# A change to a kernel

A Trainium2 kernel in Tile. Each change is traced through the code before it is run; then its result is given, and at the end why.

## The inputs

From the reference program:

~~~python
kernel_name = 'mk_conv_preact_d4_conv_nhwc96_2ac7f2'
~~~

The reference program's inputs, by name, type and shape:

~~~text
x: float32 [8, 64, 64, 96]
L0_conv_in_proj_w: float32 [384, 96]
L0_conv_conv_w: float32 [192, 1, 3, 3]
L0_conv_conv_b: float32 [192]
L0_conv_x_proj_weight: float32 [4, 38, 192]
L0_conv_dt_projs_weight: float32 [4, 192, 6]
L0_conv_dt_projs_bias: float32 [4, 192]
L0_conv_A_logs: float32 [768, 16]
L0_conv_Ds: float32 [768]
L0_conv_ln_gamma: float32 [192]
L0_conv_ln_beta: float32 [192]
L0_conv_out_proj_w: float32 [96, 192]
L1_conv_in_proj_w: float32 [384, 96]
L1_conv_conv_w: float32 [192, 1, 3, 3]
L1_conv_conv_b: float32 [192]
L1_conv_x_proj_w: float32 [4, 38, 192]
L1_conv_A_logs: float32 [4, 6]
L1_conv_Ds: float32 [4, 6, 32]
L1_conv_dt_bias: float32 [4, 6]
L1_conv_ln_w: float32 [192]
L1_conv_ln_b: float32 [192]
L1_conv_out_proj_w: float32 [96, 192]
L2_conv_in_proj_w: float32 [384, 96]
L2_conv_conv_w: float32 [192, 1, 3, 3]
L2_conv_conv_b: float32 [192]
L2_conv_x_proj_weight: float32 [4, 38, 192]
L2_conv_dt_projs_weight: float32 [4, 192, 6]
L2_conv_dt_projs_bias: float32 [4, 192]
L2_conv_A_logs: float32 [768, 16]
L2_conv_Ds: float32 [768]
L2_conv_out_norm_w: float32 [192]
L2_conv_out_norm_b: float32 [192]
L2_conv_out_proj_w: float32 [96, 192]
L3_conv_W1: float32 [384, 96]
L3_conv_b1: float32 [384]
L3_conv_W2: float32 [96, 384]
L3_conv_b2: float32 [96]
L3_conv_coef: float32 [384, 3]
~~~

## The kernel

This version passes the check below. Parts that the changes do not touch are left out, as marked.

~~~python
from contextlib import ExitStack
import numpy as np
import concourse.bass as bass
import concourse.tile as tile
from concourse import mybir
from concourse._compat import with_exitstack
F32 = mybir.dt.float32
AF = mybir.ActivationFunctionType
ALU = mybir.AluOpType
PSUM = bass.MemoryType.PSUM
DRAM = bass.MemoryType.DRAM
H = W = 64
L = H * W
DM = 96
NST = 16
RK = 6
XR = RK + 2 * NST
K = 4
LC = 512
NCH = L // LC
PARTS = (-2, -1, 0, 1, 3, 4)
NCG = 6
NSG = 4
Q = 128
NQ = L // Q
HID = 384
C_IN = 0
C_XP = C_IN + 384
C_OUT = C_XP + K * 2 * XR
C_CW = C_OUT + 192
C_CB = C_CW + 18
C_D = C_CB + 2
C_G = C_D + 8
# ... lines 34 to 39 stand in the diff
K_TF = K_ID + 128
K_TB = K_TF + 128
K_UF = K_TB + 128
K_UB = K_UF + 128
# ... lines 44 to 50 stand in the diff
    tc: tile.TileContext,
    x: bass.AP,
    w0: bass.AP,
    dt0: bass.AP,
    dx0: bass.AP,
    a0: bass.AP,
    w1: bass.AP,
    r1: bass.AP,
    w2: bass.AP,
    dt2: bass.AP,
    dx2: bass.AP,
# ... lines 62 to 64 left out
    b3: bass.AP,
    consts: bass.AP,
    out: bass.AP,
):
    nc = tc.nc
    batch = x.shape[0]
    wp = ctx.enter_context(tc.tile_pool(name="weights", bufs=1))
    def resident(name, src, shape):
        t = wp.tile(shape, F32, name=name)
        nc.sync.dma_start(t, src)
        return t
    cst = resident("cst", consts, [128, K_ALL])
    w0s = resident("w0s", w0, [DM, C_ALL])
    a0s = resident("a0s", a0, [128, K * 24])
    w1s = resident("w1s", w1, [DM, C_ALL])
    r1s = resident("r1s", r1.partition_broadcast(128), [128, 48])
    w2s = resident("w2s", w2, [DM, C_ALL])
# ... lines 82 to 88 stand in the diff
    tris = (cst[:, K_TF : K_TF + 128], cst[:, K_TB : K_TB + 128])
    past = (cst[:, K_UF : K_UF + 128], cst[:, K_UB : K_UB + 128])
# ... lines 91 to 100 stand in the diff
        nc.scalar.activation(a, a, AF.Exp)
        nc.vector.tensor_scalar_mul(a, a, -1.0)
    def skip_sum(name, w):
        d = wp.tile([DM, 2], F32, name=name)
        nc.vector.tensor_add(d, w[:, C_D : C_D + 2], w[:, C_D + 2 : C_D + 4])
        nc.vector.tensor_add(d, d, w[:, C_D + 4 : C_D + 6])
        nc.vector.tensor_add(d, d, w[:, C_D + 6 : C_D + 8])
        return d
    dsum = (skip_sum("d0", w0s), skip_sum("d1", w1s), skip_sum("d2", w2s))
    w2t = w3bs[:, : 3 * DM].rearrange("p (m c) -> p m c", m=3)
    b1 = w3bs[:, 3 * DM : 3 * DM + 3]
    coef = w3bs[:, 3 * DM + 3 : 3 * DM + 12].rearrange("p (m j) -> p m j", m=3)
    lin = wp.tile([128, 3], F32, name="lin")
    nc.vector.tensor_mul(lin, coef[:, :, 2], b1)
    nc.vector.tensor_add(lin, lin, coef[:, :, 1])
    b2 = wp.tile([128, DM], F32, name="b2")
    with (
        tc.tile_pool(name="setup", bufs=2) as sp,
        tc.tile_pool(name="setup_ps", bufs=1, space=PSUM) as pp,
    ):
        wdts = []
        for i, (dtw, dtx) in enumerate(((dt0, dx0), (dt2, dx2))):
            left = sp.tile([RK, K * 192], F32, name="left")
            nc.sync.dma_start(left, dtx)
            right = sp.tile([RK, K * 192], F32, name="right")
            nc.sync.dma_start(right, dtw)
            wdt = wp.tile([DM, K, 2, 192], F32, name=f"wdt{i}")
            for k in range(K):
                pw = pp.tile([DM, 2, 192], F32, name="pw", bufs=2)
                for hf in range(2):
                    nc.tensor.matmul(
                        pw[:, hf, :],
                        left[:, k * 192 + hf * 96 : k * 192 + hf * 96 + 96],
                        right[:, k * 192 : k * 192 + 192],
                        start=True,
                        stop=True,
# ... lines 137 to 142 stand in the diff
            nc.vector.tensor_scalar_mul(c0, ones, coef[:, m, 0:1])
            nc.tensor.matmul(pb, c0, w2t[:, m, :], start=(m == 0), stop=(m == 2))
        nc.vector.tensor_add(b2, pb, b3s)
    xp = ctx.enter_context(tc.tile_pool(name="residual", bufs=1, space=DRAM))
    def group_norm(sp, pp, xs, tag):
        stats = sp.tile([DM, 8, 6], F32, name="stats")
        for j in range(8):
            nc.vector.bn_stats(stats[:, j, :], xs[:, j * 512 : (j + 1) * 512])
        mv = sp.tile([DM, 2], F32, name="mv")
        nc.vector.bn_aggr(mv, stats)
        pm = pp.tile([DM, 512], F32, name="pm", tag=tag)
        nc.tensor.matmul(pm[:, 0:1], group, mv[:, 0:1], start=True, stop=True)
        sb = sp.tile([DM, 2], F32, name="sb")
        dev = sp.tile([DM, 1], F32, name="dev")
# ... lines 157 to 162 left out
        nc.scalar.activation(dev, pv[:, 0:1], AF.Sqrt, bias=eps[:DM])
        nc.vector.reciprocal(sb[:, 0:1], dev)
        nc.vector.scalar_tensor_tensor(
            sb[:, 1:2], sb[:, 1:2], -1.0, sb[:, 0:1], ALU.mult, ALU.mult
        )
        return sb
    def load(pool, xd):
        xs = pool.tile([DM, L], F32, name="xs", bufs=1)
        for j in range(4):
            s = slice(j * 1024, (j + 1) * 1024)
            nc.sync.dma_start(xs[:, s], xd[:, s])
        return xs
    def front(sp, xd, w, u):
        with (
            tc.tile_pool(name="front", bufs=2) as fp,
            tc.tile_pool(name="front_ps", bufs=4, space=PSUM) as pp,
        ):
            xs = load(fp, xd)
            sb = group_norm(sp, pp, xs, "pf")
# ... lines 182 to 187 left out
            for j in range(8):
                xn = fp.tile([DM, 512], F32, name="xn")
                nc.gpsimd.tensor_scalar(
                    xn, xs[:, j * 512 : (j + 1) * 512], sb[:, 0:1], sb[:, 1:2], ALU.mult, ALU.add
                )
                for hf in range(2):
# ... lines 194 to 197 left out
                    nc.scalar.copy(
# ... lines 199 to 201 left out
            for hf in range(2):
                acc = u[:, hf, :].rearrange("p (r c) -> p r c", c=64)
                for tap in range(9):
                    src = padv[:, hf, tap // 3 : tap // 3 + 64, tap % 3 : tap % 3 + 64]
                    cw = w[:, C_CW + hf * 9 + tap : C_CW + hf * 9 + tap + 1]
                    if tap == 0:
                        nc.vector.tensor_scalar_mul(acc, src, cw)
                    else:
                        nc.vector.scalar_tensor_tensor(acc, src, cw, acc, ALU.mult, ALU.add)
                nc.scalar.activation(
                    u[:, hf, :], u[:, hf, :], AF.Silu, bias=w[:, C_CB + hf : C_CB + hf + 1]
                )
        return sb
    def back(xd, w, sb, y):
        with (
            tc.tile_pool(name="back", bufs=2) as bp,
            tc.tile_pool(name="back_ps", bufs=2, space=PSUM) as pp,
        ):
            xs = load(bp, xd)
            for j in range(8):
                s = slice(j * 512, (j + 1) * 512)
# ... lines 223 to 233 left out
                nc.scalar.activation(rs, pv, AF.Sqrt, bias=eps[:DM])
                nc.vector.reciprocal(rs, rs)
                for hf in range(2):
                    nc.vector.scalar_tensor_tensor(
                        y[:, hf, s], y[:, hf, s], w[:, C_G + hf : C_G + hf + 1], rs, ALU.mult, ALU.mult
                    )
            for j in range(8):
                s = slice(j * 512, (j + 1) * 512)
                xn = bp.tile([DM, 512], F32, name="xn")
                nc.gpsimd.tensor_scalar(
                    xn, xs[:, s], sb[:, 0:1], sb[:, 1:2], ALU.mult, ALU.add
                )
                sz = bp.tile([DM, 2, 512], F32, name="sz")
                for hf in range(2):
# ... lines 248 to 252 left out
                    nc.vector.scalar_tensor_tensor(
# ... lines 254 to 257 left out
                        ALU.add,
                        ALU.mult,
# ... lines 260 to 270 left out
                nc.sync.dma_start(xd[:, s], xs[:, s])
    def view(t, wh, at, n):
        if not wh:
            return t[:, at : at + n]
        return t.rearrange("p (h w) -> p w h", w=64)[:, at // 64 : (at + n) // 64, :]
    def cut(t, wh):
        return t.rearrange("p (w h) -> p w h", h=64) if wh else t
    def selective_scan(w, wdt, a, u, y):
        xproj = w[:, C_XP : C_XP + K * 2 * XR].rearrange("p (k j r) -> p k j r", k=K, j=2)
# ... lines 280 to 287 left out
        with (
            tc.tile_pool(name="dram", bufs=2, space=DRAM) as dp,
            tc.tile_pool(name="chunk", bufs=2) as cp,
            tc.tile_pool(name="soft", bufs=1) as tp,
            tc.tile_pool(name="scan", bufs=3) as gp,
            tc.tile_pool(name="state", bufs=2) as stp,
            tc.tile_pool(name="p_misc", bufs=1, space=PSUM) as pmp,
            tc.tile_pool(name="p_du", bufs=1, space=PSUM) as pup,
            tc.tile_pool(name="p_da", bufs=3, space=PSUM) as pap,
            tc.tile_pool(name="p_y", bufs=1, space=PSUM) as pyp,
            tc.manual_schedule(),
        ):
            made = {}
            def prepare(i):
                k, c = steps[i]
                wh, at = k % 2 == 1, c * LC
                uv = [view(u[:, hf, :], wh, at, LC) for hf in range(2)]
                m = made[i] = {}
                pb = pmp.tile([128, 2, LC], F32, name="pb", tag="misc")
# ... lines 307 to 315 left out
                bcs = tp.tile([32, LC], F32, name="bcs")
                nc.scalar.copy(bcs, pb[:32, 0, :])
                bcd = dp.tile([32, LC], F32, name="bcd")
# ... lines 319 to 330 left out
                m["bc"] = bc = cp.tile([128, 2 * NSG, LC], F32, name="bc")
                src = bcd.rearrange("(j n) l -> n j l", n=4)
# ... lines 333 to 338 left out
                for hf in range(2):
                    bias = w[:, C_DTB + 2 * k + hf : C_DTB + 2 * k + hf + 1]
# ... lines 341 to 343 left out
                def repeat(hf):
                    nc.sync.dma_start(dd[hf * 96 : hf * 96 + 96], delta[:, hf, :])
                    dx = cp.tile([128, 3, LC], F32, name="dx", bufs=3)
                    src = dd[hf * 96 : hf * 96 + 96].rearrange("(q c) l -> c q l", c=32)
                    for n in range(4):
                        nc.sync.dma_start(dx[32 * n : 32 * n + 32], src)
                    m["dx"].append(dx)
                repeat(0)
                yield
                m["du"] = du = tp.tile([DM, 2, LC], F32, name="du")
                for hf in range(2):
                    nc.gpsimd.tensor_mul(
                        cut(du[:, hf, :], wh), cut(delta[:, hf, :], wh), uv[hf]
# ... lines 357 to 359 left out
                m["du2"] = du2 = cp.tile([128, 2, LC], F32, name="du2")
                for n in range(4):
                    nc.sync.dma_start(du2[32 * n : 32 * n + 32], dud)
                yield
                repeat(1)
            def spread(t):
                m, hf = made[t // units], t % units // NSG
                m["pu"] = pu = pup.tile([128, 2, LC], F32, name="pu")
                for q in range(2):
                    rows = slice(32 * q, 32 * q + 32)
                    nc.tensor.matmul(
                        pu[:, q, :], sel[rows, :], m["du"][rows, hf, :], start=True, stop=True
                    )
            def decays(t):
                m, (k, _) = made[t // units], steps[t // units]
                hf, g = t % units // NSG, t % NSG
                m["da", t] = []
                for q in range(3):
                    da = pap.tile([128, LC], F32, name="da")
                    at = 3 * hf + q
                    nc.scalar.activation(
                        da, m["dx"][hf][:, q, :], AF.Exp, scale=av4[:, k, at, g : g + 1]
                    )
                    m["da", t].append(da)
            def with_b(t):
                m, g = made[t // units], t % NSG
                db = gp.tile([128, 2, LC], F32, name="db", bufs=2)
                nc.vector.tensor_mul(
                    db, m["pu"], m["bc"][:, g : g + 1, :].to_broadcast([128, 2, LC])
                )
                m["db", t] = db
            def with_b2(t):
                m, hf, g = made[t // units], t % units // NSG, t % NSG
                db = gp.tile([128, LC], F32, name="db2")
                nc.gpsimd.tensor_mul(db, m["du2"][:, hf, :], m["bc"][:, g, :])
                m["db2", t] = db
            def total_y(t):
                m, hf, g = made[t // units], t % units // NSG, t % NSG
                hc = m.pop(("hc", t))
                if g == 0:
                    sums.append((pyp.tile([DM, LC], F32, name="py"), hf, steps[t // units]))
                for q in range(3):
                    nc.tensor.matmul(
                        sums[-1][0][32 * q : 32 * q + 32, :],
# ... lines 404 to 408 left out
            def add_y():
                py, hf, (k, c) = sums.pop(0)
                yv = view(y[:, hf, :], k % 2 == 1, c * LC, LC)
                nc.vector.tensor_add(yv, yv, cut(py, k % 2 == 1))
            parts = {}
            for i in range(len(steps)):
                for n, at in enumerate(PARTS):
                    parts.setdefault(units * (i - 1) + at, []).append(i)
            going = {}
            def prepare_parts(t):
                for i in parts.get(t, ()):
                    if i not in going:
                        going[i] = prepare(i)
                    next(going[i], None)
# ... lines 423 to 425 left out
            decays(0)
# ... lines 427 to 429 left out
            state = None
            sums = []
            for t in range(total):
# ... lines 433 to 438 left out
                last = 0 if rev else LC - 1
                way = slice(None, None, -1) if rev else slice(None)
                if j == 0:
                    before, state = state, stp.tile([128, 3 * units], F32, name="state")
                if t + 1 < total:
                    decays(t + 1)
# ... lines 445 to 448 left out
                das, db, db2 = m.pop(("da", t)), m.pop(("db", t)), m.pop(("db2", t))
                for q in range(3):
                    at = 3 * j + q
                    init = 0.0 if first else before[:, at : at + 1]
                    nc.vector.tensor_tensor_scan(
# ... lines 454 to 457 left out
                        ALU.mult,
                        ALU.add,
                    )
                nc.scalar.copy(state[:, 3 * j : 3 * j + 3], h[:, :, last])
                if t > NSG and g == 1:
                    add_y()
                hc = gp.tile([128, 3, LC], F32, name="hc", bufs=2)
                nc.gpsimd.tensor_mul(
                    hc, h, m["bc"][:, NSG + g : NSG + g + 1, :].to_broadcast([128, 3, LC])
                )
                if t + 2 < total:
                    with_b2(t + 2)
                if t > 0:
                    total_y(t - 1)
                m["hc", t] = hc
                prepare_parts(t)
            total_y(total - 1)
# ... lines 475 to 650 stand in the diff
            sb = front(lp, xd, w, u)
            y = lp.tile([DM, 2, L], F32, name="y")
            for hf in range(2):
                nc.gpsimd.tensor_scalar_mul(y[:, hf, :], u[:, hf, :], d[:, hf : hf + 1])
            scan(u, y)
            back(xd, w, sb, y)
    def spectral_layer(xd, dst):
        with tc.tile_pool(name="spec", bufs=1) as lp, tc.tile_pool(name="spec2", bufs=2) as sp:
            xs = load(lp, xd)
            xn = lp.tile([DM, L], F32, name="xn")
            xt = lp.tile([64, 64, DM], F32, name="xt", tag="turn")
            x1 = lp.tile([64, 128, DM], F32, name="x1")
            g = lp.tile([128, 128, DM], F32, name="g")
            with tc.tile_pool(name="ps0", bufs=4, space=PSUM) as pp:
                sb = group_norm(lp, pp, xs, "t")
                for j in range(8):
                    s = slice(j * 512, (j + 1) * 512)
                    nc.gpsimd.tensor_scalar(
                        xn[:, s], xs[:, s], sb[:, 0:1], sb[:, 1:2], ALU.mult, ALU.add
                    )
                for h0 in range(0, 64, 4):
                    pt = pp.tile([64, 4, DM], F32, name="pt", tag="t")
                    for i in range(4):
                        nc.tensor.transpose(
                            pt[:, i, :], xn[:, (h0 + i) * 64 : (h0 + i) * 64 + 64], ident[:DM, :DM]
                        )
                    nc.vector.tensor_copy(xt[:, h0 : h0 + 4, :], pt)
                for c0 in range(0, DM, 4):
                    pt = pp.tile([64, 4, 128], F32, name="pt", tag="t")
                    for i in range(4):
                        nc.tensor.matmul(pt[:, i, :], xt[:, :, c0 + i], up, start=True, stop=True)
                    dv = x1[:, :, c0 : c0 + 4].rearrange("p w c -> p c w")
                    if c0 % 8:
                        nc.scalar.copy(dv, pt)
                    else:
                        nc.vector.tensor_copy(dv, pt)
            with (
                tc.tile_pool(name="ps1", bufs=2, space=PSUM) as pp,
                tc.tile_pool(name="ps3", bufs=3, space=PSUM) as ph,
            ):
                for w0_ in range(0, 128, 4):
# ... lines 692 to 694 left out
                    x2 = sp.tile([DM, 4 * 128], F32, name="x2")
                    nc.scalar.copy(x2, p2.rearrange("p a b -> p (a b)"))
                    f = sp.tile([128, 3, 4 * 128], F32, name="f")
                    for m in range(3):
# ... lines 699 to 702 left out
                        nc.scalar.activation(
# ... lines 704 to 706 left out
                            scale=coef[:, m, 2:3],
                            bias=lin[:, m : m + 1],
                        )
                        nc.vector.scalar_tensor_tensor(
                            f[:, m, :], p3, b1[:, m : m + 1], f[:, m, :], ALU.add, ALU.mult
# ... lines 712 to 722 left out
                    nc.vector.tensor_add(
                        g[:, w0_ : w0_ + 4, :], p4, b2.unsqueeze(1).to_broadcast([128, 4, DM])
                    )
            with tc.tile_pool(name="ps2", bufs=3, space=PSUM) as pp:
                g2 = lp.tile([128, 64, DM], F32, name="g2", tag="turn")
                for c0 in range(0, DM, 8):
# ... lines 729 to 732 left out
                    if c0 % 16:
                        nc.scalar.copy(dv, p5)
                    else:
                        nc.vector.tensor_copy(dv, p5)
                for h0 in range(0, 64, 4):
# ... lines 738 to 740 left out
                    for i in range(4):
                        nc.tensor.transpose(
                            p7[:, i, :], xs[:, (h0 + i) * 64 : (h0 + i) * 64 + 64], ident[:DM, :DM]
                        )
                    res = sp.tile([64, 4, DM], F32, name="res")
                    nc.scalar.copy(res, p7)
                    nc.vector.tensor_add(res, res, p6)
                    nc.sync.dma_start(dst[:, h0 : h0 + 4, :], res)
    for b in range(batch):
        xd = xp.tile([DM, L], F32, name="xd")
        with (
            tc.tile_pool(name="load", bufs=1) as lp,
            tc.tile_pool(name="load_ps", bufs=2, space=PSUM) as pp,
        ):
            src = x[b : b + 1].rearrange("b h w c -> (b h w) c")
            src = src.rearrange("(t p) c -> p t c", p=128)
            tok = lp.tile([128, 32, DM], F32, name="tok")
            for j in range(4):
                eng = nc.sync if j % 2 == 0 else nc.scalar
                eng.dma_start(tok[:, j * 8 : j * 8 + 8, :], src[:, j * 8 : j * 8 + 8, :])
            for j in range(8):
                pt = pp.tile([DM, 4, 128], F32, name="pt")
                for i in range(4):
                    nc.tensor.transpose(pt[:, i, :], tok[:, 4 * j + i, :], ident)
                xs = lp.tile([DM, 512], F32, name="xs", bufs=2)
                nc.vector.tensor_copy(xs, pt.rearrange("p a b -> p (a b)"))
                nc.sync.dma_start(xd[:, j * 512 : (j + 1) * 512], xs)
        mamba_layer(xd, w0s, dsum[0], lambda u, y: selective_scan(w0s, wdts[0], a0s, u, y))
        mamba_layer(xd, w1s, dsum[1], lambda u, y: chunked_scan(w1s, u, y))
        mamba_layer(xd, w2s, dsum[2], lambda u, y: selective_scan(w2s, wdts[1], a2s, u, y))
        dst = out[b : b + 1].rearrange("b h w c -> (b h) w c").rearrange("h w c -> w h c")
        spectral_layer(xd, dst)
def _constants():
    c = np.zeros((128, K_ALL), np.float64)
    m = np.arange(128)
    r, s = m[:, None], m[None, :]
    c[:DM, K_SEL : K_SEL + 128] = r[:DM] % 32 == s % 32
    c[:, K_RED : K_RED + 32] = r % 32 == s[:, :32]
    c[:, K_ID : K_ID + 128] = r == s
    c[:, K_TF : K_TF + 128] = r <= s
# ... lines 781 to 786 stand in the diff
    keep_dn = np.where(f < 32, 1.0, np.where(f == 32, 0.5, 0.0))
    wave = np.cos(2 * np.pi * (m[:, None, None] * (m[None, :, None] - m[None, None, :]) % 128) / 128)
    low_up = np.einsum("k,kij->ij", keep_up, wave) / 128
    low_dn = np.einsum("k,kij->ij", keep_dn, wave) / 128
    c[:64, K_UP : K_UP + 128] = 2 * low_up[:, ::2].T
    c[:, K_DN : K_DN + 64] = low_dn[::2, :].T
    return c.astype(np.float32)
def _halves(v):
    v = np.asarray(v)
    lead = v.shape[:-1]
    v = v.reshape(*lead, 2, DM)
    return np.moveaxis(v, -1, 0).reshape(DM, -1)
def _pack(in_proj, conv_w, conv_b, x_proj, ds, gamma, beta, out_proj, dt_bias=None):
    xproj = np.asarray(x_proj).reshape(K, XR, 2, DM).transpose(3, 0, 2, 1).reshape(DM, -1)
    conv = np.asarray(conv_w).reshape(2, DM, 9).transpose(1, 0, 2).reshape(DM, -1)
    parts = [
        np.asarray(in_proj).T,
        xproj,
        np.asarray(out_proj).reshape(DM, 2, DM).transpose(2, 1, 0).reshape(DM, -1),
        conv,
        _halves(conv_b),
        _halves(np.asarray(ds).reshape(K, 192)),
        _halves(gamma),
        _halves(beta),
        np.zeros((DM, 8), np.float32) if dt_bias is None else _halves(dt_bias),
    ]
    return np.ascontiguousarray(np.concatenate(parts, axis=1))
def _arrays(inputs):
    i = {k: np.asarray(v) for k, v in inputs.items()}
    def selective(p, gamma, beta):
# ... lines 817 to 827 left out
        dtw = np.ascontiguousarray(i[p + "dt_projs_weight"].transpose(2, 0, 1).reshape(RK, K * 192))
        dtx = np.ascontiguousarray(
            i[p + "x_proj_weight"][:, :RK].transpose(1, 0, 2).reshape(RK, K * 192)
        )
        a = i[p + "A_logs"].reshape(K, NCG, 32, NSG, 4).transpose(4, 2, 0, 1, 3)
        return w, dtw, dtx, np.ascontiguousarray(a.reshape(128, K * 24))
# ... lines 834 to 846 left out
    r1 = np.concatenate([i[p + "dt_bias"].reshape(-1), i[p + "A_logs"].reshape(-1)])
    p = "L3_conv_"
    w3b = np.concatenate(
# ... lines 850 to 856 left out
    return {
# ... lines 858 to 868 left out
        "w3a": np.ascontiguousarray(i[p + "W1"].T),
        "w3b": np.ascontiguousarray(w3b),
        "b3": i[p + "b2"],
        "consts": _constants(),
    }
def kernel(**inputs):
# ... lines 875 to 878 left out
    for name, a in _arrays(inputs).items():
        a = np.ascontiguousarray(a)
        arrays[f"in_{name}_dram"] = a
        args.append(
            nc.dram_tensor(
# ... lines 884 to 886 left out
    shape = np.asarray(inputs["x"]).shape
    args.append(nc.dram_tensor("out_0_dram", shape, F32, kind="ExternalOutput").ap())
# ... lines 889 to 892 left out
~~~

## The check

Each version is built for the chip and then run in the instruction-level simulator with its race detector on. The run must end, and the outputs must be finite and agree with the reference within bounds. A version can fail by a data race, a semaphore race, a deadlock, NaN or inf, wrong values, a read of memory that it has not written, or a refusal by the build. The simulator fills memory that was never written with NaN and refuses most reads of bytes that still belong to an earlier tile. Tile gives a tile its slot at its first write; tiles of one tag take their slots in the order in which the code first writes them, while other ready work may be reordered; a deadlock over slots is found when the kernel is built. The race detector takes semaphore waits and drains, with what follows from them, as order. Queue order serves between TensorE's matmuls and transposes, except in the row-tile case below; on another engine it does not order a compute instruction's write after an earlier compute instruction's read, whatever the distance. It also counts as data races, when nothing orders them, two engines on one PSUM bank and 32-partition quadrant, reads included; two matmuls from different row tiles of one tiling mode into one bank and quadrant; and two Pool instructions in which different Q7 cores both read or both write the same 16 partitions, the cores being counted from each operand's start partition. A wait on an engine's compute instruction covers its earlier compute instructions. Most reads of SBUF or PSUM bytes last written under another tensor's name are refused, padding included.

## Change 1, to the kernel above

~~~diff
--- before.py
+++ after.py
@@ -34,6 +34,7 @@
 C_B = C_G + 2
 C_DTB = C_B + 2
 C_ALL = C_DTB + 8
+LWC = 6 * RK + 2
 K_SEL = 0
 K_RED = K_SEL + 128
 K_ID = K_RED + 32
@@ -44,7 +45,11 @@
 K_GRP = K_UB + 128
 K_UP = K_GRP + 96
 K_DN = K_UP + 128
-K_ALL = K_DN + 64
+K_LW = K_DN + 64
+K_DIA = K_LW + 2 * LWC
+K_S6 = K_DIA + 6
+K_BLK = K_S6 + 4 * 96
+K_ALL = K_BLK + 192
 @with_exitstack
 def tile_vision_stack(
     ctx: ExitStack,
@@ -82,7 +87,6 @@
     a2s = resident("a2s", a2, [128, K * 24])
     w3as = resident("w3as", w3a, [DM, HID])
     w3bs = resident("w3bs", w3b, [128, 3 * DM + 12])
-    b3s = resident("b3s", b3.partition_broadcast(128), [128, DM])
     sel = cst[:DM, K_SEL:K_RED]
     red = cst[:, K_RED:K_ID]
     ident = cst[:, K_ID : K_ID + 128]
@@ -91,10 +95,12 @@
     group = cst[:DM, K_GRP : K_GRP + 96]
     up = cst[:64, K_UP : K_UP + 128]
     down = cst[:, K_DN : K_DN + 64]
+    lw_fixed = cst[:, K_LW : K_LW + 2 * LWC].rearrange("p (i r) -> p i r", i=2)
+    heads = cst[:, K_DIA : K_DIA + RK]
+    sel6 = cst[:, K_S6 : K_S6 + 4 * 96].rearrange("p (j m) -> p j m", j=4)
+    block = cst[:DM, K_BLK : K_BLK + 192]
     eps = wp.tile([128, 1], F32, name="eps")
     nc.vector.memset(eps, 1e-5)
-    ones = wp.tile([128, 128], F32, name="ones")
-    nc.vector.memset(ones, 1.0)
     avg = wp.tile([DM, DM], F32, name="avg")
     nc.vector.memset(avg, 1.0 / 192)
     for a in (a0s, a2s, r1s[:, 24:48]):
@@ -137,6 +143,10 @@
                     )
                 nc.vector.tensor_copy(wdt[:, k, :, :], pw)
             wdts.append(wdt)
+        ones = sp.tile([128, 128], F32, name="ones", bufs=1)
+        nc.vector.memset(ones, 1.0)
+        b3s = sp.tile([128, DM], F32, name="b3s", bufs=1)
+        nc.sync.dma_start(b3s, b3.partition_broadcast(128))
         pb = pp.tile([128, DM], F32, name="pb")
         for m in range(3):
             c0 = sp.tile([128, 128], F32, name="c0")
@@ -475,176 +485,298 @@
             add_y()
     def chunked_scan(w, u, y):
         xproj = w[:, C_XP : C_XP + K * 2 * XR].rearrange("p (k j r) -> p k j r", k=K, j=2)
-        for o in range(2):
-            with (
-                tc.tile_pool(name="order", bufs=1) as op,
-                tc.tile_pool(name="chunk1", bufs=2) as cp,
-                tc.tile_pool(name="state1", bufs=3) as stp,
-            ):
-                xt = op.tile([128, NQ, 192], F32, name="xt")
-                xd = op.tile([128, NQ, 2, XR], F32, name="xd")
-                dt = op.tile([128, NQ, 2, RK], F32, name="dt")
-                dt_a = op.tile([128, NQ, 2, RK], F32, name="dt_a")
-                e_cum = op.tile([128, NQ, 2, RK], F32, name="e_cum")
-                d_end = op.tile([128, NQ, 2, RK], F32, name="d_end")
-                e_all = op.tile([128, NQ, 2, RK], F32, name="e_all")
-                t1 = op.tile([128, NQ, 2, RK], F32, name="t1")
-                with (
-                    tc.tile_pool(name="pt", bufs=2, space=PSUM) as ptp,
-                    tc.tile_pool(name="px", bufs=2, space=PSUM) as pxp,
-                    tc.tile_pool(name="pc", bufs=1, space=PSUM) as pcp,
-                ):
-                    for c in range(NQ):
-                        if o == 0:
-                            uv = [u[:, hf, c * Q : (c + 1) * Q] for hf in range(2)]
-                        else:
-                            uc = cp.tile([DM, 2, Q], F32, name="uc")
-                            for hf in range(2):
-                                nc.gpsimd.tensor_copy(
-                                    cut(uc[:, hf, :], True), view(u[:, hf, :], True, c * Q, Q)
-                                )
-                            uv = [uc[:, hf, :] for hf in range(2)]
-                        pt = ptp.tile([128, 192], F32, name="pt")
-                        for hf in range(2):
-                            nc.tensor.transpose(
-                                pt[:, hf * 96 : hf * 96 + 96], uv[hf], ident[:DM, :DM]
-                            )
-                        nc.scalar.copy(xt[:, c, :], pt)
-                        if c % 4 == 0:
-                            px = pxp.tile([128, 4, 2, XR], F32, name="px")
-                        for hf in range(2):
+        yr = y.rearrange("p j (h w) -> p j w h", w=64)
+        with tc.tile_pool(name="both", bufs=1) as bo, tc.tile_pool(name="bcd", bufs=1, space=DRAM) as bdp:
+            lw = bo.tile([128, 2, NQ, LWC], F32, name="lw")
+            for i in range(2):
+                (nc.gpsimd.tensor_copy if i else nc.vector.tensor_copy)(
+                    lw[:, i, :, :], lw_fixed[:, i : i + 1, :].to_broadcast([128, NQ, LWC])
+                )
+            bts = [bo.tile([DM, 4 * Q], F32, name=f"bt{n}") for n in range(2)]
+            for bt in bts:
+                nc.gpsimd.memset(bt, 0.0)
+            bcds = [bdp.tile([32, L], F32, name=f"bcd{k}") for k in range(K)]
+            for o in range(2):
+                with tc.tile_pool(name="order", bufs=1) as op:
+                    chunked_order(o, xproj, u, y, yr, lw, bts, bcds, op)
+    def chunked_order(o, xproj, u, y, yr, lw, bts, bcds, op):
+        xt = op.tile([128, NQ, 192], F32, name="xt")
+        xd = op.tile([128, NQ, 2, RK + NST], F32, name="xd")
+        dt = op.tile([128, NQ, 2, RK], F32, name="dt")
+        d_end = op.tile([128, NQ, 2, RK], F32, name="d_end")
+        with (
+            tc.tile_pool(name="turn", bufs=2) as cp,
+            tc.tile_pool(name="pt", bufs=2, space=PSUM) as ptp,
+            tc.tile_pool(name="px", bufs=2, space=PSUM) as pxp,
+            tc.tile_pool(name="pc", bufs=2, space=PSUM) as pcp,
+            tc.tile_pool(name="pr", bufs=2, space=PSUM) as prp,
+        ):
+            for j in range(2):
+                for i in range(2):
+                    k = o + 2 * i
+                    pr = prp.tile([128, 4 * Q], F32, name="pr")
+                    for hf in range(2):
+                        for g in range(4):
                             nc.tensor.matmul(
-                                px[:, c % 4, :, :],
-                                uv[hf],
-                                xproj[:, o::2, hf, :],
+                                pr[32 * g : 32 * g + 32, :],
+                                xproj[:, k, hf, RK:XR],
+                                view(u[:, hf, :], o == 1, (4 * j + g) * 4 * Q, 4 * Q),
                                 start=(hf == 0),
                                 stop=(hf == 1),
                             )
-                        if c % 4 == 3:
-                            nc.vector.tensor_copy(xd[:, c - 3 : c + 1, :, :], px)
-                    for i in range(2):
-                        k = o + 2 * i
-                        bias = r1s[:, k * RK : (k + 1) * RK]
-                        nc.vector.tensor_add(
-                            t1[:, :, i, :],
-                            xd[:, :, i, 0:RK],
-                            bias.unsqueeze(1).to_broadcast([128, NQ, RK]),
+                    bcs = cp.tile([128, 4 * Q], F32, name="bcs")
+                    nc.vector.tensor_copy(bcs, pr)
+                    for g in range(4):
+                        at = (4 * j + g) * 4 * Q
+                        nc.sync.dma_start(
+                            bcds[k][:, at : at + 4 * Q], bcs[32 * g : 32 * g + 32, :]
                         )
-                    nc.scalar.activation(dt, t1, AF.Softplus)
-                    for i in range(2):
-                        k = o + 2 * i
-                        a = r1s[:, 24 + k * RK : 24 + (k + 1) * RK]
-                        nc.vector.tensor_mul(
-                            dt_a[:, :, i, :],
-                            dt[:, :, i, :],
-                            a.unsqueeze(1).to_broadcast([128, NQ, RK]),
+            for c in range(NQ):
+                if o == 0:
+                    uv = [u[:, hf, c * Q : (c + 1) * Q] for hf in range(2)]
+                else:
+                    uc = cp.tile([DM, 2, Q], F32, name="uc", bufs=4)
+                    nc.gpsimd.tensor_copy(cut(uc[:, 0, :], True), view(u[:, 0, :], True, c * Q, Q))
+                    nc.scalar.copy(cut(uc[:, 1, :], True), view(u[:, 1, :], True, c * Q, Q))
+                    uv = [uc[:, hf, :] for hf in range(2)]
+                pt = ptp.tile([128, 192], F32, name="pt")
+                for hf in range(2):
+                    nc.tensor.transpose(pt[:, hf * 96 : hf * 96 + 96], uv[hf], ident[:DM, :DM])
+                (nc.vector.tensor_copy if c % 2 else nc.scalar.copy)(xt[:, c, :], pt)
+                if c % 4 == 0:
+                    px = pxp.tile([128, 4, 2, RK + NST], F32, name="px")
+                for hf in range(2):
+                    nc.tensor.matmul(
+                        px[:, c % 4, :, :],
+                        uv[hf],
+                        xproj[:, o::2, hf, : RK + NST],
+                        start=(hf == 0),
+                        stop=(hf == 1),
+                    )
+                if c % 4 == 3:
+                    nc.vector.tensor_copy(xd[:, c - 3 : c + 1, :, :], px)
+            for i in range(2):
+                k = o + 2 * i
+                bias = r1s[:, k * RK : (k + 1) * RK]
+                nc.vector.tensor_add(
+                    dt[:, :, i, :],
+                    xd[:, :, i, 0:RK],
+                    bias.unsqueeze(1).to_broadcast([128, NQ, RK]),
+                )
+            nc.scalar.activation(dt, dt, AF.Softplus)
+            for i in range(2):
+                k = o + 2 * i
+                a = r1s[:, 24 + k * RK : 24 + (k + 1) * RK]
+                dt_a = lw[:, i, :, RK : 2 * RK]
+                nc.vector.tensor_mul(
+                    dt_a, dt[:, :, i, :], a.unsqueeze(1).to_broadcast([128, NQ, RK])
+                )
+                pe = pcp.tile([128, NQ, RK], F32, name="pe")
+                nc.tensor.matmul(pe, past[i], dt_a, start=True, stop=True)
+                nc.scalar.activation(d_end[:, :, i, :], pe, AF.Exp)
+            nc.vector.tensor_mul(d_end, d_end, dt)
+        with (
+            tc.tile_pool(name="quad", bufs=3) as qp,
+            tc.tile_pool(name="chunk1", bufs=4) as cp,
+            tc.tile_pool(name="state1", bufs=3) as stp,
+            tc.tile_pool(name="p_quad", bufs=2, space=PSUM) as pqp,
+            tc.tile_pool(name="p_seg", bufs=2, space=PSUM) as psg,
+            tc.tile_pool(name="p_y", bufs=1, space=PSUM) as pyp,
+            tc.tile_pool(name="p_st", bufs=1, space=PSUM) as pst,
+            tc.manual_schedule(),
+        ):
+            quads = {}
+            count = [0]
+            def quad(i, base):
+                m = quads[i, base] = {}
+                here = slice(base * Q, (base + 4) * Q)
+                src = bcds[o + 2 * i]
+                bt = bts[count[0] % 2]
+                count[0] += 1
+                nc.sync.dma_start(bt[:NST], src[:NST, here])
+                cr = qp.tile([DM, 4 * Q], F32, name="cr", bufs=2)
+                for h in range(RK):
+                    nc.sync.dma_start(cr[NST * h : NST * h + NST], src[NST:, here])
+                pl = pqp.tile([128, 2, 256], F32, name="pl", tag="quad")
+                for part, at in ((0, RK), (1, 0)):
+                    for j in range(4):
+                        nc.tensor.matmul(
+                            pl[32 * j : 32 * j + 32, part, :Q],
+                            lw[:, i, base + j, at : at + 32],
+                            tris[i],
+                            start=True,
+                            stop=True,
                         )
-                        pc = pcp.tile([128, NQ, RK], F32, name="pc", bufs=2)
-                        nc.tensor.matmul(pc, tris[i], dt_a[:, :, i, :], start=True, stop=True)
-                        nc.scalar.activation(e_cum[:, :, i, :], pc, AF.Exp)
-                        pe = pcp.tile([128, NQ, RK], F32, name="pe", bufs=2)
-                        nc.tensor.matmul(pe, past[i], dt_a[:, :, i, :], start=True, stop=True)
-                        nc.scalar.activation(d_end[:, :, i, :], pe, AF.Exp)
-                    nc.vector.tensor_mul(d_end, d_end, dt)
-                    pa = pcp.tile([128, NQ, 2, RK], F32, name="pa", tag="pc", bufs=2)
-                    nc.tensor.matmul(pa, ones, dt_a, start=True, stop=True)
-                    nc.scalar.activation(e_all, pa, AF.Exp)
-                with (
-                    tc.tile_pool(name="p_bc", bufs=1, space=PSUM) as pbp,
-                    tc.tile_pool(name="p_cb", bufs=1, space=PSUM) as pcb,
-                    tc.tile_pool(name="p_seg", bufs=2, space=PSUM) as psg,
-                    tc.tile_pool(name="p_yc", bufs=1, space=PSUM) as pyc,
-                    tc.tile_pool(name="p_st", bufs=1, space=PSUM) as pst,
-                ):
-                    for i in range(2):
-                        k = o + 2 * i
-                        state = None
-                        order = range(NQ) if i == 0 else range(NQ - 1, -1, -1)
-                        for n, c in enumerate(order):
-                            if n % 4 == 0:
-                                base = c - c % 4
-                                uv = [
-                                    view(u[:, hf, :], o == 1, base * Q, 4 * Q) for hf in range(2)
-                                ]
-                                bc = cp.tile([NST, 2, 4 * Q], F32, name="bc")
-                                for m in range(2):
-                                    pb = pbp.tile([NST, 4 * Q], F32, name="pb")
-                                    at = RK + NST * m
-                                    for hf in range(2):
-                                        nc.tensor.matmul(
-                                            pb,
-                                            xproj[:, k, hf, at : at + NST],
-                                            uv[hf],
-                                            start=(hf == 0),
-                                            stop=(hf == 1),
-                                        )
-                                    nc.scalar.copy(bc[:, m, :], pb)
-                            here = slice((c % 4) * Q, (c % 4) * Q + Q)
-                            cb = pcb.tile([128, Q], F32, name="cb")
+                yield
+                m["lr"] = lr = qp.tile([128, 2, Q], F32, name="lr", bufs=4)
+                nc.scalar.copy(lr, pl[:, :, :Q])
+                m["rr"] = rr = qp.tile([128, RK, Q], F32, name="rr")
+                nc.gpsimd.tensor_mul(
+                    rr,
+                    lr[:, 1:2, :].to_broadcast([128, RK, Q]),
+                    heads.unsqueeze(2).to_broadcast([128, RK, Q]),
+                )
+                yield
+                pd = pqp.tile([128, 4, Q], F32, name="pd", tag="quad")
+                for j in range(4):
+                    nc.tensor.matmul(
+                        pd[:DM, j, :], sel6[:, j, :], lr[:, 0, :], start=True, stop=True
+                    )
+                cb = pqp.tile([128, 4, Q], F32, name="cb", tag="quad")
+                for j in range(4):
+                    at = slice(j * Q, j * Q + Q)
+                    nc.tensor.matmul(cb[:, j, :], bt[:, at], cr[:, at], start=True, stop=True)
+                yield
+                m["ec"] = ec = qp.tile([DM, 4, Q], F32, name="ec")
+                nc.scalar.activation(ec, pd[:DM], AF.Exp)
+                m["cbm"] = cbm = qp.tile([128, 4, Q], F32, name="cbm", bufs=4)
+                nc.vector.tensor_mul(cbm, cb, tris[i].unsqueeze(1).to_broadcast([128, 4, Q]))
+                m["ce"] = ce = qp.tile([DM, 4, Q], F32, name="ce", bufs=4)
+                nc.gpsimd.tensor_mul(ce, ec, cr.rearrange("p (j t) -> p j t", j=4))
+            items = []
+            for n in range(NQ):
+                items += [(0, n), (1, NQ - 1 - n)]
+            states = [None, None]
+            live = {}
+            def by_head(v, n):
+                return v.unsqueeze(2).to_broadcast([128, RK, n])
+            def sums(n):
+                for e in (n, n + 1):
+                    i, c = items[e]
+                    live[e] = it = {"sg": psg.tile([128, 2, 4, Q], F32, name="sg")}
+                    if e + 2 < len(items):
+                        it["bw"] = bw = cp.tile([128, RK, NST], F32, name="bw")
+                        nc.gpsimd.tensor_mul(
+                            bw,
+                            xd[:, c, i, RK : RK + NST]
+                            .unsqueeze(1)
+                            .to_broadcast([128, RK, NST]),
+                            by_head(d_end[:, c, i, :], NST),
+                        )
+                for p in range(2):
+                    for e in (n, n + 1):
+                        i, c = items[e]
+                        m, j = quads[i, c - c % 4], c % 4
+                        rows = slice(32 * j, 32 * j + 32)
+                        nc.tensor.matmul(
+                            live[e]["sg"][:, p, :3, :],
+                            m["lr"][rows, 0, :],
+                            m["rr"][rows, 3 * p : 3 * p + 3, :],
+                            start=True,
+                            stop=True,
+                        )
+            def decays(n):
+                for e in (n, n + 1):
+                    i, c = items[e]
+                    it = live[e]
+                    it["wt"] = wt = cp.tile([128, RK, Q], F32, name="wt")
+                    sg = it.pop("sg")[:, :, :3, :]
+                    nc.scalar.activation(sg, sg, AF.Abs)
+                    nc.scalar.activation(
+                        wt.rearrange("p (a h) t -> p a h t", a=2), sg, AF.Exp, scale=-1.0
+                    )
+                    it["xdt"] = xdt = cp.tile([128, RK, 32], F32, name="xdt")
+                    nc.gpsimd.tensor_mul(
+                        xdt,
+                        xt[:, c, :].rearrange("p (h d) -> p h d", h=RK),
+                        by_head(dt[:, c, i, :], 32),
+                    )
+            def shares(n):
+                if "bw" not in live[n]:
+                    return
+                st = pst.tile([DM, 2, 192], F32, name="st")
+                for e in (n, n + 1):
+                    i, c = items[e]
+                    it = live[e]
+                    it["st"] = st[:, i, :]
+                    nc.tensor.matmul(
+                        st[:, i, :],
+                        it["bw"].rearrange("p h n -> p (h n)"),
+                        xt[:, c, :],
+                        start=True,
+                        stop=True,
+                    )
+            def weights(n):
+                for e in (n, n + 1):
+                    i, c = items[e]
+                    m, j, it = quads[i, c - c % 4], c % 4, live[e]
+                    it["before"] = states[i]
+                    if "st" in it:
+                        new = stp.tile([DM, 192], F32, name=f"state{i}")
+                        if states[i] is None:
+                            nc.vector.tensor_mul(new, it["st"], block)
+                        else:
+                            own = stp.tile([DM, 192], F32, name="own", bufs=1)
+                            nc.vector.tensor_mul(own, it["st"], block)
+                            last = Q - 1 if i == 0 else 0
+                            nc.vector.scalar_tensor_tensor(
+                                new,
+                                states[i],
+                                m["ec"][:, j, last : last + 1],
+                                own,
+                                ALU.mult,
+                                ALU.add,
+                            )
+                        states[i] = new
+                    nc.vector.tensor_mul(
+                        it["wt"],
+                        it["wt"],
+                        m["cbm"][:, j : j + 1, :].to_broadcast([128, RK, Q]),
+                    )
+            def outputs(n):
+                py = pyp.tile([DM, 2, 2, Q], F32, name="py")
+                for e in (n, n + 1):
+                    i, c = items[e]
+                    m, j, it = quads[i, c - c % 4], c % 4, live[e]
+                    it["py"] = py[:, i, :, :]
+                    for hf in range(2):
+                        for q in range(3):
+                            h = 3 * hf + q
                             nc.tensor.matmul(
-                                cb, bc[:, 0, here], bc[:, 1, here], start=True, stop=True
+                                py[32 * q : 32 * q + 32, i, hf, :],
+                                it["xdt"][:, h, :],
+                                it["wt"][:, h, :],
+                                start=True,
+                                stop=it["before"] is None,
                             )
-                            cbm = cp.tile([128, Q], F32, name="cbm")
-                            nc.vector.tensor_mul(cbm, cb, tris[i])
-                            r = cp.tile([128, RK, Q], F32, name="r")
-                            nc.gpsimd.tensor_mul(
-                                r,
-                                tris[i].unsqueeze(1).to_broadcast([128, RK, Q]),
-                                dt_a[:, c, i, :].unsqueeze(2).to_broadcast([128, RK, Q]),
+                        if it["before"] is not None:
+                            nc.tensor.matmul(
+                                py[:, i, hf, :],
+                                it["before"][:, 96 * hf : 96 * hf + 96],
+                                m["ce"][:, j, :],
+                                start=False,
+                                stop=True,
                             )
-                            wt = cp.tile([128, RK, Q], F32, name="wt")
-                            for p in range(2):
-                                hs = slice(3 * p, 3 * p + 3)
-                                sg = psg.tile([128, 3, Q], F32, name="sg")
-                                nc.tensor.matmul(sg, past[i], r[:, hs, :], start=True, stop=True)
-                                nc.scalar.activation(wt[:, hs, :], sg, AF.Exp)
-                            nc.vector.tensor_mul(
-                                wt, wt, cbm.unsqueeze(1).to_broadcast([128, RK, Q])
-                            )
-                            xc = xt[:, c, :].rearrange("p (h d) -> p h d", h=RK)
-                            def by_head(v, rows=128):
-                                return v.unsqueeze(2).to_broadcast([rows, RK, 32])
-                            xdt = cp.tile([128, RK, 32], F32, name="xdt")
-                            nc.gpsimd.tensor_mul(xdt, xc, by_head(dt[:, c, i, :]))
-                            yp = pyc.tile([128, RK, 32], F32, name="yp")
-                            for hd in range(RK):
-                                nc.tensor.matmul(
-                                    yp[:, hd, :], wt[:, hd, :], xdt[:, hd, :], start=True, stop=True
-                                )
-                            yc = cp.tile([128, RK, 32], F32, name="yc")
-                            if state is None:
-                                nc.vector.tensor_copy(yc, yp)
-                            else:
-                                yi = pyc.tile([128, RK, 32], F32, name="yi")
-                                nc.tensor.matmul(
-                                    yi, bc[:, 1, here], state, start=True, stop=True
-                                )
-                                nc.vector.tensor_mul(yc, yi, by_head(e_cum[:, c, i, :]))
-                                nc.vector.tensor_add(yc, yc, yp)
-                            if n + 1 < NQ:
-                                xde = cp.tile([128, RK, 32], F32, name="xde")
-                                nc.gpsimd.tensor_mul(xde, xc, by_head(d_end[:, c, i, :]))
-                                sp = pst.tile([NST, RK, 32], F32, name="sp")
-                                nc.tensor.matmul(
-                                    sp, xd[:, c, i, RK : RK + NST], xde, start=True, stop=True
-                                )
-                                before, state = state, stp.tile([NST, RK, 32], F32, name="state")
-                                if before is None:
-                                    nc.vector.tensor_copy(state, sp)
-                                else:
-                                    nc.vector.tensor_mul(
-                                        state, before, by_head(e_all[:NST, c, i, :], NST)
-                                    )
-                                    nc.vector.tensor_add(state, state, sp)
-                            yt = pyc.tile([DM, 2, Q], F32, name="yt")
-                            ycf = yc.rearrange("p h d -> p (h d)")
-                            for hf in range(2):
-                                nc.tensor.transpose(
-                                    yt[:, hf, :], ycf[:, hf * 96 : hf * 96 + 96], ident
-                                )
-                            for hf in range(2):
-                                yv = view(y[:, hf, :], o == 1, c * Q, Q)
-                                nc.vector.tensor_add(yv, yv, cut(yt[:, hf, :], o == 1))
+            def add_y(n):
+                for e in (n, n + 1):
+                    i, c = items[e]
+                    py = live.pop(e)["py"]
+                    if o == 0:
+                        yv = y[:, :, c * Q : c * Q + Q]
+                    else:
+                        yv = yr[:, :, 2 * c : 2 * c + 2, :]
+                        py = py.rearrange("p j (w h) -> p j w h", h=64)
+                    nc.vector.tensor_add(yv, yv, py)
+            parts = {}
+            for p in range(NQ // 4):
+                for i, base in ((0, 4 * p), (1, NQ - 4 - 4 * p)):
+                    for n in range(4):
+                        parts.setdefault(4 * p - 5 + i + n, []).append((n % 2 == 0, (i, base)))
+            going = {}
+            for n in range(-5, NQ):
+                def at(f, t):
+                    if 0 <= t < NQ:
+                        f(2 * t)
+                at(decays, n + 1)
+                at(outputs, n)
+                at(shares, n + 1)
+                at(sums, n + 2)
+                for _, key in sorted(parts.get(n, ()), key=lambda x: x[0]):
+                    if key not in going:
+                        going[key] = quad(*key)
+                    next(going[key], None)
+                at(weights, n + 1)
+                at(add_y, n)
     def mamba_layer(xd, w, d, scan):
         with tc.tile_pool(name="layer", bufs=1) as lp:
             u = lp.tile([DM, 2, L], F32, name="u")
@@ -781,6 +913,14 @@
     c[:, K_TB : K_TB + 128] = r >= s
     c[:, K_UF : K_UF + 128] = r > s
     c[:, K_UB : K_UB + 128] = r < s
+    for i, edge in enumerate((0, 127)):
+        c[edge, K_LW + i * LWC : K_LW + i * LWC + RK] = -1
+        c[edge, K_LW + i * LWC + 2 * RK : K_LW + i * LWC + 3 * RK] = 1
+    h = np.arange(RK)
+    c[:, K_DIA : K_DIA + RK] = (m[:, None] % 32 < 2 * RK) & (m[:, None] % 32 % RK == h)
+    for j in range(4):
+        c[:, K_S6 + 96 * j : K_S6 + 96 * j + 96] = r == 32 * j + s[:, :96] // NST
+    c[:DM, K_BLK : K_BLK + 192] = r[:DM] // NST == np.arange(192)[None, :] // 32
     c[:DM, K_GRP : K_GRP + 96] = (r[:DM] // 3 == s[:, :DM] // 3) / 3.0
     f = np.minimum(m, 128 - m)
     keep_up = np.where(f <= 32, 1.0, 0.0)
~~~

### Trace

1. Hunks, in order.
 - Constants: LWC = 38; K_ALL grows from 1088 to 1746 columns (K_LW, K_DIA, K_S6, K_BLK).
 - Weights: `b3s` and `ones` leave pool "weights" for "setup" (bufs=1). New views are `lw_fixed`, `heads`, `sel6`, `block`.
 - `chunked_scan`: new pool "both" (`lw`, two `bt`) and DRAM tiles `bcd0..3`. Each order has a first phase (`pr`, `pt`, `px`, `pe`) and a manual-schedule phase (tags `quad`, `sg`, `py`, `st`; SBUF `lr`, `rr`, `cr`, `ec`, `cbm`, `ce`, `bw`, `wt`, `xdt`, `state0/1`, `own`).
 - `_constants`: fills the new columns.

2. Moved tiles. `memset(ones)` and the DMA into `b3s` both come before `tensor_scalar_mul(c0, ones, ...)` and `tensor_add(b2, pb, b3s)`, inside the same pool scope. The old chunked reader `matmul(pa, ones, ...)` is removed. No printed later line reads either name.

3. Constants. For i=0 the edge row is 0, and `tris[0][0, s]` is 1 for every s; for i=1 it is row 127 of `r >= s`, also all 1. Slice `at=RK` covers columns 6..37: rows 0..5 give cum(s), rows 6..11 give 1, the rest 0. Slice `at=0` gives -1 in rows 0..5, cum in rows 6..11, and 1 in rows 12..17. Do rows 12..17 spoil the product? `heads` requires `m % 32 < 2 * RK`, so `rr` is 0 there. The product is cum(t) - cum(s) per head.

4. `activation(sg, sg, AF.Abs)` then Exp with scale -1. With dt_a negative, on the kept side (s<=t for i=0) cum(t)-cum(s) <= 0, so exp(-|d|) is the right decay. On the other side the value is at most 1 and `cbm` zeroes it, so no inf. `ec` is exp(cum) <= 1.

5. State path. `sel6[:, j, :]` picks row 32j+h for output row 16h+n; `ec` is thus per (h, n). `bw` is B·d_end and `st` is [96, 192]; `block` keeps head h against columns 32h..32h+31. The decay column is 127 for i=0 and 0 for i=1, the full sum in each case. `it["before"] = states[i]` is taken before the update. The `ce` product adds before·C·exp(cum). `cb` contracts 96 rows: `bt` is zero outside rows 0..15, and the `cr` copies are all written by six DMAs of 16 rows. Values agree with the old formula.

6. PSUM banks. Phase one: pt 2, px 2 (704 B each), pe 2 (768 B), pr 2: 8. Phase two: quad 2, `sg` 4096 B × 2 = 4, `py` 2048 B = 1, `st` 1536 B = 1: 8. Both fit exactly. `sg[:, p, :3, :]` is 384 columns in one bank.

7. has_written. In `pr` the hf=0 starts for g=0..3 are open together, each in its own quadrant; the Trainium skill's PSUM page says groups in different quadrants of one bank are independent. In `py`, three `start=True` writes cover quadrants 0..2 for columns (i, hf), followed at once by the `start=False` matmul onto those columns, so it adds. The next hf clears bits only of finished groups. On the first item `before` is None and `stop` is true.

8. Row tiles. `sums` uses rows 32j; for pair n, c = n and 31-n, so j and 3-j differ. Do they meet in a bank? Each e has its own `sg`. Reuse at the next pair follows the Exp of `decays`, emitted before `sums`, so a wait on ScalarE stands between different row tiles. Start partition 96 is a legal tile position (0/32/64/96).

9. Loop order in time, p = 0. T=-5: quad0 part 0. T=-4: quad0 part 1, then quad1 part 0. T=-3: quad1 part 1, quad0 part 2. T=-2: `sums(0)`, needing `lr`/`rr` of both, present; then quad0 part 3, quad1 part 2. T=-1: `decays(0)`, `shares(0)`, `sums(2)` (pair 1), quad1 part 3, then quad0' part 0, `weights(0)`. At T=0 `outputs(0)` finds `ce`. Each key exists before its read.

10. Slots of tag `quad` (2): pl0; read; pl1; read; pd0, cb0; both read at T=-2 before pd1, cb1; both read at T=-1 before pl0'. The sort puts odd parts first, which closes it.

11. Other slots, middle trip. `rr` (3): rr1' is allocated at T=4p+1 into rr0's slot; its last read is the `sums` of chunk 4p+3 at T=4p+1, emitted before the parts. `ec` (3): ec1' at T=4p+3 takes ec0's slot, last read by `weights` at T=4p+2. `cr` (2): quad0' at T=4p-1, its old reader `ce` at 4p-2. `wt`, `xdt` (4): `decays` two pairs on comes after `outputs`. `py` (1), `st` (1): allocated, then read within the trip. `bw` (4): `shares` precedes the next pair but one. Last pair, e=62, 63: no `bw`, `shares` returns, `"st" in it` is false; `before` still feeds outputs. No cycle.

12. Operands. GpSimd reads only SBUF (`lr`, `heads`, `xd`, `cr`, `xt`). DVE operations have at most one PSUM input. For o=1 `add_y` has `yr[:, :, 2c:2c+2, :]`, three free dims (2, 2, 64); the skill describes tensor_tensor's layout as three 3-D patterns with partitions held separately, so it fits. Two w values of 64 h values are exactly Q=128. All these operands start at partition 0, so quadrants and Pool cores agree.

13. First write before read. `bcd{k}` takes rows B then C from `bcs`, eight pieces of 512, for exactly the k = o, o+2 that this order reads. `lr` covers all 128 rows because `pl` has four quadrants. Unwritten `sg[..., 3, :]`, `pl[..., 128:]` and `pd` rows 96..127 are never read: the slices are `:3`, `:Q`, `[:DM]`. `lw` is copied whole before dt_a overwrites columns 6..11.

14. SBUF sum in bytes. Weights: 7008 + 11040 + 768 + 192 + 1536 + 1216 + 32 + 384 + 96 + 32 + 384 + 12288 = 34976. Chunked phase two: u, y 65536; both 13824; order 33280; quad 39936; chunk1 16896; state1 5376; norm scratch about 320. Total about 210,100, against about 208 KiB: about 2,700 left.
 Spectral: 34976 + 155648 + about 320 + spec2 19456 = about 210,400 from printed tiles: about 2,400 left.
 The selective scan's total cannot be formed: `h` and `delta` stand in left-out lines. Its growth is 1760 bytes padded for `cst`, less 896 for the moved tiles: net about 1.75 KB before padding, so 2656 - 896 = 1760.

15. Correction to step 14: `cst` goes from 4352 to 7008 padded, +2656; less 896 gives +1760. The totals stand.

16. Weighing. Mathematics, accumulation bits, banks and slots close. The riskiest new access is the row-tiled `sums` matmul into a reused `sg` bank, closed by `decays(n + 1)` standing before `sums(n + 2)`. What remains is the space margin of the selective scan, unseen, and fp32 cancellation in cum(t)-cum(s), which is of rounding size. A pass is forecast.

Verdict before the run: it passes the check (chance of passing: 80 in 100).

### Result

The version passed the check. It also gave the right result on a Trainium2 chip.

## Why change 1 passed

A near version deadlocked:

~~~text
DeadlockException: Deadlock detected!
Tile rr_8186 (needed by I-8187, InstTensorTensor from kernel.py::614) is waiting for a slot of tag 'rr' (without tag= or offset=, a tile's tag is its name) of pool 'quad' (bufs=3); all of that tag's slots are held by rr_8026, rr_8047, rr_8121.
Tile cr_8323 (needed by I-8324, InstDMACopy from kernel.py::599) is waiting for a slot of tag 'cr' (without tag= or offset=, a tile's tag is its name) of pool 'quad' (bufs=2); all of that tag's slots are held by cr_8080, cr_8126.
If the tiles on a line above must be live at the same time, raise bufs= for their tag or give some of them another tag.
  line 1030, in kernel: with tile.TileContext(nc) as tc:
~~~

From that version to this one:

~~~diff
--- before.py
+++ after.py
@@ -632,5 +632,4 @@
                 m["cbm"] = cbm = qp.tile([128, 4, Q], F32, name="cbm", bufs=4)
                 nc.vector.tensor_mul(cbm, cb, tris[i].unsqueeze(1).to_broadcast([128, 4, Q]))
-                yield
                 m["ce"] = ce = qp.tile([DM, 4, Q], F32, name="ce", bufs=4)
                 nc.gpsimd.tensor_mul(ce, ec, cr.rearrange("p (j t) -> p j t", j=4))
@@ -762,8 +761,8 @@
             for p in range(NQ // 4):
                 for i, base in ((0, 4 * p), (1, NQ - 4 - 4 * p)):
-                    for n in range(5):
-                        parts.setdefault(4 * p - 6 + i + n, []).append((n % 2 == 0, (i, base)))
+                    for n in range(4):
+                        parts.setdefault(4 * p - 5 + i + n, []).append((n % 2 == 0, (i, base)))
             going = {}
-            for n in range(-6, NQ):
+            for n in range(-5, NQ):
                 def at(f, t):
                     if 0 <= t < NQ:
@@ -772,4 +771,5 @@
                 at(outputs, n)
                 at(shares, n + 1)
+                at(sums, n + 2)
                 for _, key in sorted(parts.get(n, ()), key=lambda x: x[0]):
                     if key not in going:
@@ -778,5 +778,4 @@
                 at(weights, n + 1)
                 at(add_y, n)
-                at(sums, n + 2)
     def mamba_layer(xd, w, d, scan):
         with tc.tile_pool(name="layer", bufs=1) as lp:
~~~

The tightest reuse is tag `rr` of pool `quad`, with three slots. In the passing code the backward quad of round p+1 allocates `rr` at trip 4p+1 and takes the slot of the forward quad of round p. The last read of that old tile is the `sums` call for chunk 4p+3, also at trip 4p+1. `at(sums, n + 2)` stands before the `parts` loop, so the read comes first.

In the near version `4 * p - 6 + i + n` puts that allocation at trip 4p, and `sums` ran last in its trip, with the read still at 4p+1. At trip 0 the fourth `rr` therefore waits on the first. The message shows this: `rr_8186` waits while `rr_8026`, `rr_8047` and `rr_8121` hold all slots. `cr_8323` is likely a consequence: the `ce` product that frees `cr_8080` is a later Pool instruction than the stuck `rr` product.

Dropping the `yield` before `ce` lets the later start still have `ce` ready for `outputs`. With five parts, the backward quad of round p would make `ce` at trip 4p, after `outputs` had asked for it (first at trip 4, since at trip 0 `before` is None and `ce` is not read). The deciding rule, from the message and the stated Tile rules: under this fixed order, a slot's old tile must have its last reader issued before the tile that reuses it is first written, where that reader itself waits on work that the waiting write holds up on its engine.

The trace in hindsight. The forecast was right. Step 11 decided it: "rr1' is allocated at T=4p+1 into rr0's slot", with the last read "emitted before the parts". Steps 9 and 10 supply the trip order. Step 16 ranked the `sg` bank reuse as riskiest; the near run shows the tighter point was `rr`, already closed in step 11. Step 14 is false where it gives 1760 bytes as the growth of `cst`: that growth is 2656, and 1760 is the net after the 896 moved, as step 15 corrects. Step 9 says that `outputs(0)` finds `ce`: it is ready by then, but that call does not read it, because `before` is None; the first read is at trip 1. Neither slip touches the verdict. Recounted: `K_ALL` 1746, weights 34976 bytes, chunked phase 210112, spectral layer 210368, eight PSUM banks in each phase. The selective scan's space rested on left-out lines; the pass settles that it fits. The pass also settles the cancellation doubt within the check's bounds, and the chip run gave the right result.

To carry over. When a hand-ordered software pipeline with `manual_schedule` reuses tiles across rounds, write for each tag the trip and the place within the trip of the last read and of the allocation that takes that slot. A tie within one trip is decided by the call order, where the last read waits on work that the waiting write would hold up on its engine.
